# A change to a kernel

A Trainium2 kernel in raw Bass. Each change is traced through the code before it is run; then its result is given, and at the end why.

## The inputs

The reference program's inputs, by name, type and shape:

~~~text
x: float32 [4096, 256]
adj: bool [4096, 4096]
L0_gnn_masked_x: float32 [4096, 256]
L0_gnn_Wlq: float32 [256, 256]
L0_gnn_Wlk: float32 [256, 256]
L0_gnn_Wlv: float32 [256, 256]
L0_gnn_blv: float32 [256]
L0_gnn_Wgq: float32 [256, 256]
L0_gnn_Wgk: float32 [256, 256]
L0_gnn_Wgv: float32 [256, 256]
L0_gnn_bgv: float32 [256]
L0_gnn_Wes: float32 [256, 1]
L0_gnn_Wev: float32 [256, 256]
L0_gnn_bev: float32 [256]
L0_ffn_ln_g: float32 [256]
L0_ffn_ln_b: float32 [256]
L0_ffn_attn_w: float32 [256, 256]
L0_ffn_attn_b: float32 [256]
L0_ffn_gate_w: float32 [8, 256]
L0_ffn_fc1_w: float32 [8, 1024, 256]
L0_ffn_fc1_b: float32 [8, 1024]
L0_ffn_fc2_w: float32 [8, 256, 1024]
L0_ffn_fc2_b: float32 [8, 256]
L0_ffn_next_w: float32 [256, 256]
L0_ffn_next_b: float32 [256]
~~~

## The kernel

This version passes the check below. Parts that the changes do not touch are left out, as marked.

~~~python
import concourse.bass as bass
from concourse import mybir
from contextlib import ExitStack
fp32 = mybir.dt.float32
fp32r = mybir.dt.float32r
uint8 = mybir.dt.uint8
ALU = mybir.AluOpType
ACT = mybir.ActivationFunctionType
AX = mybir.AxisListType
N, D, E, HID = 4096, 256, 8, 1024
P = 128
KD = D // P
NT = N // P
CH = 512
TG = CH // P
NG = N // CH
HB = HID // P
RUN = 2 * P
# ... lines 19 to 21 left out
WLV, WEV, WATT, WNEXT = range(4)
BLOCKS = E
KT = NT
TILES = BLOCKS * KT
LEAD = 5
LAG = KT + LEAD
SLOTS = 37
AHEAD = 2
LASTS = KT - 1
VRING = 3
def wait(engine, semaphore, value):
    if isinstance(value, int) and value <= 0:
        return
    engine.wait_ge(semaphore, value)
def split_product(nc, out, lhs, rhs, start=True, stop=True):
    pairs = [(lh, rh, k, len(lhs)) for k, (lh, rh) in enumerate(zip(lhs, rhs))]
    for (l_hi, l_lo), (r_hi, r_lo), k, n in pairs:
        nc.tensor.matmul(out, l_hi, r_hi, start=start and k == 0, stop=False)
        nc.tensor.matmul(out, l_hi, r_lo, start=False, stop=False)
        last = nc.tensor.matmul(out, l_lo, r_hi, start=False, stop=stop and k == n - 1)
    return last
def gnn_moe_kernel(nc, x, mx, mxT, adj, wlqT, wlkT, wgkT, wgqT, wgv, bgv, wes, wlv, blv, wev, bev,
                   ln_g, ln_b, attn_wT, attn_b, next_wT, next_b, b1, b2, wffn, out):
    def scratch(name, shape, dt=fp32):
        return nc.dram_tensor(name, shape, dt, kind="Internal").ap()
    v_dram = scratch("v_scratch", (NT, P, 2 * D))
    q_dram = scratch("q_scratch", (BLOCKS, P, KD, CH))
    uhi_dram = scratch("uhi_scratch", (BLOCKS, P, KD, CH))
    ulo_dram = scratch("ulo_scratch", (BLOCKS, P, KD, CH))
    coef_dram = scratch("coef_scratch", (BLOCKS, P, 3, TG))
# ... lines 52 to 57 stand in the diff
            return ctx.enter_context(nc.sbuf_tensor(name, shape, dt))
        def size_of(shape, dt):
            size = mybir.dt.size(dt)
            for n in shape[1:]:
                size *= n
            return size
        def region(start, end):
            position = [start]
# ... lines 66 to 74 left out
        def sem(name):
            return ctx.enter_context(nc.semaphore(name))
        settled = {}
        def settle(engine):
            if engine.engine not in settled:
                settled[engine.engine] = sem(f"settled_{len(settled)}")
# ... lines 81 to 85 left out
        ident = sb("ident", [P, P])
        wes_b = sb("wes_b", [P, D])
        wg_b = sb("wg_b", [P, D])
        lnT_at = nc.sbuf_base
        lnT_hi = sb("lnT_hi", [P, KD, N], fp32r)
        lnT_lo = sb("lnT_lo", [P, KD, N], fp32r)
        slots_at = nc.sbuf_base
        SLOT = CH * 4
        rings_at = slots_at + SLOTS * SLOT
# ... lines 95 to 101 stand in the diff
        q_hi = rings("q_hi", [P, 2, KD, CH], fp32r)
        adj8 = rings("adj8", [P, 2, 4 * CH], uint8)
        bias = rings("bias", [P, 2, CH])
        mxt = rings("mxt", [P, D])
        gv_b = rings("gv_b", [P, D])
        bev_b = rings("bev_b", [P, D])
        flow_at = q_at + 8 * SLOT + 4 * CH * 2 + 2 * SLOT + 3 * D * 4
        p_hi = rings("p_hi", [P, 3, CH], fp32r)
# ... lines 110 to 112 left out
        uT_at = flow_at + 13 * SLOT
        uT = rings("uT", [P, KD, CH])
        uT_low = nc.alloc_sbuf_tensor_at("uT_low", [P, KD, CH], fp32r, offset=uT_at)
        kt_out = nc.alloc_sbuf_tensor_at("kt_out", [P, TG, D], fp32, offset=uT_at)
        uT_high = rings("uT_high", [P, KD, CH], fp32r)
        extras = rings("extras", [P, 2, 2, TG])
        extra_top = rings("extra_top", [P, 2, TG])
        top = rings("top", [P, 2, TG])
# ... lines 121 to 127 stand in the diff
        b2_c = rings("b2_c", [P, E * KD])
        coef4 = rings("coef4", [P, 3, TG])
        cst6 = rings("cst6", [P, TG, 6])
        cmv = rings("cmv", [P, 2, 2, 2])
        cve = rings("cve", [P, 2, 2, 2])
        crstd = rings("crstd", [P, 2, 2, 2])
        mhalf4 = rings("mhalf4", [P, 2, 2])
# ... lines 135 to 145 left out
        def under_slot(first, last):
            return region(slots_at + first * SLOT, slots_at + (last + 1) * SLOT)
# ... lines 148 to 164 left out
        before = region(flow_at, uT_at + 4 * SLOT)
# ... lines 166 to 172 left out
        x_in = [sem(f"x_in{i}") for i in range(2)]
        mg_in = [sem(f"mg_in{i}") for i in range(2)]
        wq_loaded, wg_loaded, w_loaded, rows_loaded, wlv_loaded = (
            sem(n) for n in ("wq_loaded", "wg_loaded", "w_loaded", "rows_loaded", "wlv_loaded"))
        ident_ready, consts_ready, ones_ready = sem("ident_ready"), sem("consts_ready"), sem("ones_ready")
        stats_done, mv_ready, veps_ready, rstd_ready, ln_ready = (
            sem(n) for n in ("stats_done", "mv_ready", "veps_ready", "rstd_ready", "ln_ready"))
        nmr_ready, vhi_ready, vlo_ready, v_stored, tr_done, thi_ready, tlo_ready = (
            sem(n) for n in ("nmr_ready", "vhi_ready", "vlo_ready", "v_stored", "tr_done", "thi_ready", "tlo_ready"))
        mhi_ready, mlo_ready, mlo_0_ready, q_done, q_copied, q_stored = (
            sem(n) for n in ("mhi_ready", "mlo_ready", "mlo_0_ready", "q_done", "q_copied", "q_stored"))
        qw_done, qw_ready, qwhi_ready, qwlo_ready, gw_done, gw_ready = (
            sem(n) for n in ("qw_done", "qw_ready", "qwhi_ready", "qwlo_ready", "gw_done", "gw_ready"))
        xtotal_ready, xbar_ready, xbar_added, xbar_fixed, rows_done, attc_done, attg_ready = (
            sem(n) for n in ("xtotal_ready", "xbar_ready", "xbar_added", "xbar_fixed", "rows_done",
                             "attc_done", "attg_ready"))
        wlv_ready, whi_ready, wlo_ready, w_stored, row_ready = (
            sem(n) for n in ("wlv_ready", "whi_ready", "wlo_ready", "w_stored", "row_ready"))
        q0hi_ready, attcol_ready, wes_loaded, mx0_loaded = (sem(n) for n in ("q0hi_ready", "attcol_ready", "wes_loaded", "mx0_loaded"))
        q_loaded = [sem(f"q_loaded{i}") for i in range(2)]
        adj_in = [sem(f"adj_in{i}") for i in range(2)]
        v_loaded = [sem(f"v_loaded{i}") for i in range(VRING)]
        mx_loaded, qhi_ready, qlo_ready = sem("mx_loaded"), sem("qhi_ready"), sem("qlo_ready")
        def load_queries(sp, n):
            sp.dma_start(q_raw[:, n % 2], q_dram[n]).then_inc(q_loaded[n % 2], 16)
        def load_adjacency(sp, g):
            sp.dma_start(adj8[:, g % 2], adj[g // (KT // 4), g % (KT // 4)]).then_inc(adj_in[g % 2], 16)
        def load_values(sp, i):
            sp.dma_start(v_in[:, i % VRING].bitcast(fp32),
                         v_dram[2 * i % KT:2 * i % KT + 2].rearrange("t p c -> p t c")).then_inc(v_loaded[i % VRING], 16)
# ... lines 203 to 206 left out
        u_ps = [ps(ctx, f"u_ps{k}") for k in range(KD)]
        kept_ps = ps(ctx, "kept_ps")
        mb_ps = ps(ctx, "mb_ps")
        mt_ps = ps(ctx, "mt_ps")
        tr_ps, q_ps = u_ps, [mb_ps, mt_ps]
        qw_ps, gw_ps, attc_ps = s_ps
        score_done, bias_ready, masked, kept, centred = (
# ... lines 214 to 233 stand in the diff
            return y >= LAST + 4 and y % 3 == 2
        def late_lows(y):
            return sum(is_late(i) for i in range(y))
        def freed(slot):
            return TILES - SLOTS + slot + 4
        def centred_in(t):
            y = t - LAG + AHEAD
# ... lines 241 to 247 left out
        h_ps, y_ps, zp_ps = [mb_ps, mt_ps], u_ps, kept_ps
# ... lines 249 to 290 left out
        u_loaded, mt_loaded, x_loaded, b_loaded, w_back, rows_back = (
            sem(n) for n in ("u_loaded", "mt_loaded", "x_loaded", "b_loaded", "w_back", "rows_back"))
        w_late = sem("w_late")
        raw_in = [sem(f"raw_in{i}") for i in range(4)]
        out_stored = [sem(f"out_stored{i}") for i in range(2)]
        (ehi_ready, elo_ready, mthi_ready, mtlo_ready, ktg_ready, kt_ready, kt_stored, kt_loaded,
         proj_done, comb_ready, vp_taken, resm_ready, x1_ready) = (sem(n) for n in (
             "ehi_ready", "elo_ready", "mthi_ready", "mtlo_ready", "ktg_ready", "kt_ready", "kt_stored", "kt_loaded",
             "proj_done", "comb_ready", "vp_taken", "resm_ready", "x1_ready"))
        (half_ready, cst_done, cmv_ready, cve_ready, crstd_ready, xn_ready, xf_ready, nt_done, nthi_ready, ntlo_ready,
         att_done, xft_done, xaf_ready, xa_ready, xthi_ready, xtlo_ready) = (sem(n) for n in (
             "half_ready", "cst_done", "cmv_ready", "cve_ready", "crstd_ready", "xn_ready", "xf_ready", "nt_done",
             "nthi_ready", "ntlo_ready", "att_done", "xft_done", "xaf_ready", "xa_ready", "xthi_ready", "xtlo_ready"))
        (fc1_done, gelu_done, hhi_ready, hlo_ready, y_half_done, fc2_done, y_ready, yhi_ready, ylo_ready, z_done, zt_ready, zg_ready,
         o_ready, x1_saved, x1_moved) = (sem(n) for n in (
             "fc1_done", "gelu_done", "hhi_ready", "hlo_ready", "y_half_done", "fc2_done", "y_ready", "yhi_ready", "ylo_ready",
             "z_done", "zt_ready", "zg_ready", "o_ready", "x1_saved", "x1_moved"))
        def last_layer_bank(e, m):
            return h_ps[0] if e == E - 1 and m == 1 else zp_ps
# ... lines 310 to 315 stand in the diff
                def load_results(n):
                    sp.dma_start(uT_hi[:, :, :].bitcast(fp32), uhi_dram[n]).then_inc(u_loaded, 16)
                    sp.dma_start(uT_lo[:, :, :].bitcast(fp32), ulo_dram[n]).then_inc(u_loaded, 16)
                    sp.dma_start(coef4[:, :, :], coef_dram[n]).then_inc(u_loaded, 16)
                    sp.dma_start(kt[:, :, :], kt_dram[n]).then_inc(kt_loaded, 16)
                def load_inputs(n):
                    load_turned(n)
# ... lines 323 to 432 left out
                    group(g)
                sp.wait_ge(q_stored, 16 * (NG - 1))
                load_queries(sp, 1)
                load_masked_rows(sp, 1, 0)
                sp.wait_ge(v_stored, 16 * NG)
                sp.wait_ge(q_done, 2 * NG)
                for i in range(VRING):
# ... lines 440 to 446 stand in the diff
                        load_adjacency(sp, t // 4 + 1)
                    i = (t - LAG + 4) // 2
                    if (t - LAG) % 2 == 0 and VRING <= i < TILES // 2:
                        sp.wait_ge(pv_done, 2 * i - 4)
                        load_values(sp, i)
                    first_loads(t)
                    if k == 1 and 1 <= n < BLOCKS - 1:
                        sp.wait_ge(score_done, KT * n)
                        load_queries(sp, n + 1)
                    if k in (7, 13, 19, 25) and n < BLOCKS:
                        m = 4 * n + (k - 7) // 6 + 1
# ... lines 458 to 473 stand in the diff
                for i in range(4):
                    load_weights(1, i)
                for e in range(E + 1):
                    if e + 2 < E:
                        load_tokens(e + 2)
                    if e > 0:
                        store(e - 1)
                    if e < E:
                        sp.wait_ge(x1_saved, 16 * e + 16)
                        if e == 0:
                            sp.wait_ge(kt_ready, 4 * BLOCKS)
                            sp.dma_start(kt_dram[BLOCKS - 1], kt_out[:, :, :]).then_inc(kt_stored, 16)
                            sp.wait_ge(kt_stored, 16 * BLOCKS)
                            sp.wait_ge(u_stored, 32 * BLOCKS)
# ... lines 488 to 495 left out
                sp.wait_ge(u_stored, 32 * BLOCKS)
                sp.wait_ge(coef_stored, 16 * BLOCKS)
# ... lines 498 to 500 left out
            def _(pool):
                def bias_of(t):
# ... lines 503 to 506 left out
                    nc.gpsimd.tensor_scalar(bias[:, t % 2], adj8[:, t // 4 % 2, t % 4 * CH:(t % 4 + 1) * CH], -MASKED, MASKED,
                                            ALU.mult, ALU.add).then_inc(bias_ready, 1)
                def low_weight(y):
                    pool.wait_ge(phi_ready, y + 1)
                    pool.wait_ge(pall_ready, y + 1)
                    wait(pool, pv_done, y - 1)
                    nc.gpsimd.tensor_tensor(out=p_lo[:, y % 2], in0=p_all[:, y % 2], in1=p_hi[:, y % 3].bitcast(fp32),
                                            op=ALU.subtract).then_inc(plo_ready, 1)
                def low_queries(n, k):
                    pool.wait_ge(qhi_ready, n)
                    nc.gpsimd.tensor_tensor(out=q_lo[:, n % 2, k], in0=q_raw[:, n % 2, k], in1=q_hi[:, n % 2, k].bitcast(fp32),
# ... lines 518 to 524 stand in the diff
                    pool.wait_ge(cmv_ready, 4 * n + 2 * q + 2)
                    nc.gpsimd.tensor_scalar(cve[:, q, 0], cmv[:, q, :, 1], EPS, 0.0, ALU.add, ALU.add).then_inc(cve_ready, 1)
                    nc.gpsimd.tensor_scalar(cve[:, q, 1], cmv[:, q, :, 1], 1.0 + EPS, EPS * EPS, ALU.mult, ALU.add).then_inc(cve_ready, 1)
                    pool.wait_ge(cve_ready, 4 * n + 2 * q + 2)
                    nc.gpsimd.tensor_tensor(out=crstd[:, q], in0=cve[:, q], in1=mhalf4[:, :, :], op=ALU.pow).then_inc(crstd_ready, 1)
                def low_weights(e, j):
                    pool.wait_ge(ehi_ready, 8 * e + j + 1)
                    nc.gpsimd.tensor_tensor(out=e_lo[:, j], in0=raw[:, j], in1=e_hi[:, j].bitcast(fp32), op=ALU.subtract).then_inc(elo_ready, 1)
# ... lines 533 to 538 left out
                def output(e, m):
# ... lines 540 to 542 left out
                    nc.gpsimd.tensor_tensor(out=o4[:, m], in0=zg[:, m], in1=x1_here[:, 2 * m:2 * m + 2], op=ALU.add).then_inc(o_ready, 1)
# ... lines 544 to 550 left out
                def reciprocal_deviation(g):
                    pool.wait_ge(mv_ready, 4 * g + 4)
                    nc.gpsimd.tensor_scalar(veps[:, :], mv[:, g % 2, :, 1], EPS, 0.0, ALU.add, ALU.add).then_inc(veps_ready, 1)
# ... lines 554 to 569 left out
                nc.gpsimd.memset(ident[:, :], 0.0).then_inc(ident_ready, 1)
                pool.wait_ge(ident_ready, 1)
                nc.gpsimd.affine_select(out=ident[:, :], in_=ident[:, :], compare_op=ALU.not_equal, fill=1.0, base=0,
# ... lines 573 to 603 left out
                        bias_of(t + 5)
                for t in range(KT, STEPS):
                    n, k = divmod(t, KT)
                    if t > 0 and t + 1 < TILES:
                        bias_of(t + 1)
                    y = t - LAG + AHEAD
                    if 0 <= y < TILES and not is_late(y):
                        low_weight(y)
# ... lines 612 to 618 stand in the diff
                low_weights(0, 3)
                low_weights(0, 4)
                low_masked(1)
                for d in range(KD):
                    low_result(BLOCKS - 1, d)
                for e in range(E):
                    n = e + 1
                    for j in range(HB - WLEFT, HB):
# ... lines 627 to 645 left out
            def _(dve):
                def centre(y):
                    n, k = divmod(y, KT)
                    if k == 0:
                        dve.wait_ge(spread_done, n + 1)
                    dve.wait_ge(masked, y + 1)
                    nc.vector.tensor_tensor(scores[:, y % SLOTS], scores[:, y % SLOTS], mb_ps[:, :], ALU.subtract).then_inc(centred, 1)
                def mask(t):
# ... lines 654 to 664 left out
                    nc.vector.tensor_tensor(scores[:, t % SLOTS], s_ps[t % 3][:, :], bias[:, t % 2], ALU.add).then_inc(masked, 1)
                def keep(t):
                    n, k = divmod(t, KT)
                    if k == 0:
                        return
                    dve.wait_ge(masked, t + 1)
                    if k == 1:
# ... lines 672 to 690 stand in the diff
                                                   op0=ALU.mult, op1=ALU.add, accum_out=extras[:, n % 2, 0, j:j + 1]).then_inc(extra_dotted, 1)
                    dve.wait_ge(extra_dotted, 8 * n + 2 * j + 1)
                    nc.vector.tensor_tensor_reduce(out=mt_ps[:, D:2 * D], in0=mxt[:, :], in1=wes_b[:, :], scale=1.0 / SCALE, scalar=0.0,
# ... lines 694 to 702 stand in the diff
                def take_second(n):
                    dve.wait_ge(pv_done, KT * n + KT)
                    if n == 0:
                        dve.wait_ge(q_stored, 16 * (NG - 1))
                    wait(dve, kt_stored, 16 * n)
                    wait(dve, u_stored, 32 * n)
                    nc.vector.tensor_copy(uT[:, 1], u_ps[1][:, :]).then_inc(u1_copied, 1)
                def shares(n):
# ... lines 711 to 718 stand in the diff
                    dve.wait_ge(coef_ready, 3 * n + 1)
                    for r in range(2):
                        nc.vector.tensor_tensor(coefs[:, 1 + r], extra_exp[:, n % 2, r], coefs[:, 0], ALU.mult).then_inc(coef_ready, 1)
                def late_low(y):
                    dve.wait_ge(phi_ready, y + 1)
                    dve.wait_ge(pall_ready, y + 1)
                    wait(dve, pv_done, y - 1)
# ... lines 726 to 728 left out
                def extra_rows(n):
                    for tt in range(TG):
                        dve.wait_ge(ktg_ready, 4 * n + tt + 1)
                        nc.vector.scalar_tensor_tensor(out=kt_out[:, tt], in0=bev_b[:, :], scalar=coefs[:, 2, tt:tt + 1], in1=kt_out[:, tt],
                                                       op0=ALU.mult, op1=ALU.add).then_inc(kt_ready, 1)
                def combine(n, tt):
# ... lines 735 to 739 left out
                    nc.vector.scalar_tensor_tensor(out=comb[:, tt % 2], in0=bank[:, D:2 * D], scalar=coef4[:, 2, tt:tt + 1],
                                                   in1=kt[:, tt], op0=ALU.mult, op1=ALU.add).then_inc(comb_ready, 1)
                    dve.wait_ge(comb_ready, 4 * n + tt + 1)
                    nc.vector.scalar_tensor_tensor(out=res[:, tt], in0=bank[:, 0:D], scalar=coef4[:, 0, tt:tt + 1],
                                                   in1=comb[:, tt % 2], op0=ALU.mult, op1=ALU.add).then_inc(vp_taken, 1)
                def residual(n, q):
# ... lines 746 to 751 left out
                    nc.vector.tensor_tensor(x1_next[:, tiles], resm[:, :, :], x4[:, tiles], ALU.add).then_inc(x1_ready, 1)
# ... lines 753 to 770 left out
                def attended(n, q):
# ... lines 772 to 774 left out
                    nc.vector.tensor_tensor(bank[:, :], bank[:, :], xa[:, q, :], ALU.add).then_inc(xa_ready, 1)
# ... lines 776 to 779 left out
                def last_bias(e, m):
# ... lines 781 to 784 left out
                    for s in range(2):
                        nc.vector.tensor_tensor(zt[:, m, s], last_layer_bank(e, m)[:, s * D:(s + 1) * D], nextb_b[:, :], ALU.add).then_inc(zt_ready, 1)
# ... lines 787 to 813 left out
                def expert(e):
                    n = e + 1
                    for j in range(HB):
# ... lines 817 to 819 left out
                            attended(n, 0)
                            low_normed(n, 1)
                        if n < E and j == 6:
                            low_input(n, 0)
                        if n < E and j == 7:
                            attended(n, 1)
                        dve.wait_ge(hhi_ready, 8 * e + j + 1)
# ... lines 827 to 833 stand in the diff
                        if n < E:
                            if j == 0:
                                combine(n, 0)
                                combine(n, 1)
                                residual(n, 0)
                                moments(n, 0)
                            if j == 1:
# ... lines 841 to 871 left out
                def first_extra(j, row, out, scale, kind, count):
                    nc.vector.tensor_tensor_reduce(out=out, in0=mx0[:, j], in1=row[:, :], scale=scale, scalar=0.0,
                                                   op0=ALU.mult, op1=ALU.add, accum_out=extras[:, 0, kind, j:j + 1]).then_inc(extra_dotted, 1)
# ... lines 875 to 886 left out
                for g in range(NG + 1):
# ... lines 888 to 893 left out
                    if g == NG:
                        dve.wait_ge(thi_ready, 2 * NG)
                        nc.vector.tensor_reduce(xtotal[:, :], xsum[:, :, :], AX.X, ALU.add).then_inc(xtotal_ready, 1)
# ... lines 897 to 900 left out
                    for i in range(4):
# ... lines 902 to 906 left out
                        if i == 1 and g == NG:
                            dve.wait_ge(xbar_added, 1)
                            nc.vector.tensor_scalar(xbar_c[0:1, 0], mb_ps[0:1, 0:P], -1.0, 1.0, ALU.mult, ALU.add).then_inc(xbar_fixed, 1)
                        if i == 2 and g + 1 < NG:
                            low_masked_half(g + 1)
                    if g == 0:
# ... lines 913 to 917 left out
                        nc.vector.tensor_tensor(attc_c[:, :], attc_ps[:, 0:KD], attnb_c[:, :], ALU.add).then_inc(attcol_ready, 1)
# ... lines 919 to 931 left out
                nc.vector.tensor_copy(wg_b[:, :], mt_ps[:, D:2 * D]).then_inc(row_ready, 1)
                nc.vector.tensor_tensor(gv_b[:, :], mt_ps[:, 0:D], gv_b[:, :], ALU.add).then_inc(row_ready, 1)
                dve.wait_ge(row_ready, 1)
                for j in range(TG):
                    first_extra(j, wg_b, mb_ps[:, j % 2 * D:(j % 2 + 1) * D], 1.0, 0, TG + j + 1)
                top_extra(0)
                for t in range(KT, STEPS):
                    n, k = divmod(t, KT)
                    ended = ends_block(t)
                    if ended is not None:
                        take_second(ended)
                    y = t - LAG + AHEAD - 1
# ... lines 944 to 965 stand in the diff
                take_second(BLOCKS - 1)
                for e in range(E):
                    expert(e)
                for m in range(2):
                    last_bias(E - 1, m)
                for m in range(2):
                    dve.wait_ge(zg_ready, 2 * (E - 1) + m + 1)
                    dve.wait_ge(out_stored[m], 16 * (E - 1))
                    dve.wait_ge(x1_moved, 16 * E)
                    nc.vector.tensor_tensor(o4[:, m], zg[:, m], x1_here[:, 2 * m:2 * m + 2], ALU.add).then_inc(o_ready, 1)
            @block.scalar
            def _(act):
                def exponentials(y):
                    act.wait_ge(centred, y + 1)
# ... lines 980 to 990 left out
                def take_first(n):
                    act.wait_ge(pv_done, KT * n + KT)
# ... lines 993 to 996 left out
                    nc.scalar.activation(uT[:, 0], u_ps[0][:, :], ACT.Copy).then_inc(u0_copied, 1)
                def high_result(n):
                    if n == 0:
                        act.wait_ge(extra_dotted, 2 * TG)
                    act.wait_ge(u0_copied, n + 1)
                    act.wait_ge(u1_copied, n + 1)
                    nc.scalar.activation(uT_high[:, :, :], uT[:, :, :], ACT.Copy).then_inc(uhigh_ready, 1)
# ... lines 1004 to 1012 left out
                def scaled_rows(n):
                    act.wait_ge(coef_ready, 3 * n + 3)
                    act.wait_ge(u_stored, 32 * n + 32)
                    for tt in range(TG):
                        nc.scalar.activation(kt_out[:, tt], gv_b[:, :], ACT.Copy, scale=coefs[:, 1, tt:tt + 1]).then_inc(ktg_ready, 1)
# ... lines 1018 to 1057 left out
                def expert(e):
                    n = e + 1
                    for j in range(HB):
# ... lines 1061 to 1066 left out
                        if e == j == 0:
                            high_masked(1)
                            high_result(BLOCKS - 1)
# ... lines 1070 to 1089 left out
                        if e == 0 and j == 6:
                            scaled_rows(BLOCKS - 1)
# ... lines 1092 to 1101 left out
                def normalise(g):
# ... lines 1103 to 1106 left out
                    for j in range(TG):
                        last = nc.scalar.activation(lnf[:, j, 1:D], xg[:, g % 2, j, 1:D], ACT.Identity, scale=rstd[:, g % 2, j:j + 1],
                                                    bias=nmr[:, g % 2, j:j + 1])
                    last.then_inc(ln_ready, 1)
# ... lines 1111 to 1157 left out
                for t in range(KT, STEPS):
                    n, k = divmod(t, KT)
                    ended = ends_block(t)
                    if ended is not None:
                        take_first(ended)
                    y = t - LAG + AHEAD
                    if 0 <= y < TILES:
                        exponentials(y)
                    if n > 0 and k == 5 and n <= BLOCKS:
                        extra_weights(n - 1)
                    if k == 9 and n + 1 < BLOCKS:
                        high_queries(n + 1)
# ... lines 1170 to 1176 stand in the diff
                nc.scalar.activation(table_in[:, :], ident[:, 0:1], ACT.Gelu)
                take_first(BLOCKS - 1)
                high_weights(0, 3)
                high_weights(0, 4)
                act.wait_ge(b_loaded, 32)
                for e in range(E):
                    expert(e)
# ... lines 1184 to 1186 left out
            def _(pe):
                def score(t):
                    n, k = divmod(t, KT)
# ... lines 1190 to 1195 left out
                def weigh(x):
                    n, k = divmod(x, KT)
                    i = x // 2
                    if k == 0:
                        wait(pe, u0_copied, n)
# ... lines 1201 to 1207 left out
                            nc.tensor.matmul(u_ps[d][:, :], v_in[:, i % VRING, x % 2, at:at + P], p_hi[:, x % 3],
                                             start=k == 0 and part == 0, stop=False)
                    if is_late(x):
                        pe.wait_ge(late_low_ready, late_lows(x + 1))
                    else:
                        pe.wait_ge(plo_ready, x + 1 - late_lows(x + 1))
                    for d in range(KD):
# ... lines 1215 to 1240 stand in the diff
                    if n == tt == 0:
                        pe.wait_ge(masked, TILES)
                        pe.wait_ge(w_back, 32)
                    if tt == 0:
                        pe.wait_ge(u_loaded, 48 * n + 48)
                        pe.wait_ge(mtlo_ready, n + 1)
                        wait(pe, xtlo_ready, 2 * n)
                    elif tt == 1:
# ... lines 1249 to 1257 left out
                def turn(bank, tiles, q):
                    for k in range(KD):
                        for s in range(2):
                            last = nc.tensor.transpose(bank[:, k * RUN + s * P:k * RUN + (s + 1) * P],
                                                       tiles[:, 2 * q + s, k * P:(k + 1) * P], ident[:, :])
                    return last
# ... lines 1264 to 1277 left out
                def attend(n, q):
# ... lines 1279 to 1285 left out
                    for m in range(KD):
                        ms = slice(m * P, (m + 1) * P)
                        last = split_product(nc, (ap_ps, vp_ps)[q][:, m * RUN:(m + 1) * RUN], parts(w_hi, w_lo, WATT, ms),
                                             [(nT_hi[:, k], nT_lo[:, k]) for k in range(KD)])
                    last.then_inc(att_done, 1)
                def first_layer(e, j):
                    pe.wait_ge(elo_ready, 8 * e + j + 1)
                    if j == 0:
# ... lines 1294 to 1301 stand in the diff
                                  [(xT_hi[:, e % 2, k], xT_lo[:, e % 2, k]) for k in range(KD)]).then_inc(fc1_done, 1)
                def second_layer(e, j):
                    pe.wait_ge(hlo_ready, 8 * e + j + 1)
                    if j == 0:
                        wait(pe, y_ready, 2 * e)
                    for k in range(KD):
                        ks = slice(D + k * P, D + (k + 1) * P)
                        last = split_product(nc, y_ps[k][:, :], [(e_hi[:, j, ks], e_lo[:, j, ks])],
                                             [(h_hi[:, j % HR], h_lo[:, j % HR])], start=j == 0, stop=j == HB - 1)
                        if j == HB - 1 and k == 0:
                            last.then_inc(y_half_done, 1)
                    last.then_inc(fc2_done, 1)
                def last_layer(e, m):
# ... lines 1315 to 1319 left out
                    if bank is zp_ps:
                        wait(pe, zt_ready, 4 * e + 2 * m)
                    for s in range(2):
                        ts = slice((2 * m + s) * P, (2 * m + s + 1) * P)
                        last = split_product(nc, bank[:, s * D:(s + 1) * D],
                                             [(y_hi[:, k, ts], y_lo[:, k, ts]) for k in range(KD)],
                                             parts(w_hi, w_lo, WNEXT, slice(None)))
                    last.then_inc(z_done, 1)
# ... lines 1328 to 1338 left out
                    if i == 19:
                        attend(0, 0)
                        turn_normed(0, 1)
                    if i == 23:
                        attend(0, 1)
                        turn_first(0, 1)
                def expert(e):
# ... lines 1346 to 1353 stand in the diff
                            last_layer(e - 1, j // 2)
                        if n < E:
                            if j == 0:
                                project(n, 0)
                                project(n, 1)
                            if j == 1:
                                project(n, 2)
# ... lines 1361 to 1372 left out
                def fold(out, done):
                    for m in range(KD):
                        for k in range(KD):
                            last = nc.tensor.matmul(out[:, m * D:(m + 1) * D], wq_in[:, 0, k, m * P:(m + 1) * P], wq_in[:, 1, k, :],
                                                    start=k == 0, stop=k == KD - 1)
                    last.then_inc(done, 1)
                def turn_keys(g):
                    pe.wait_ge(ln_ready, g + 1)
                    wait(pe, tlo_ready, 2 * g)
                    for k in range(KD):
                        for j in range(TG):
                            last = nc.tensor.transpose(tr_ps[k][:, j * P:(j + 1) * P], lnf[:, j, k * P:(k + 1) * P], ident[:, :])
                        last.then_inc(tr_done, 1)
# ... lines 1386 to 1397 left out
                for g in range(NG + 1):
# ... lines 1399 to 1401 left out
                    if g == 0:
# ... lines 1403 to 1409 left out
                        for m in range(KD):
                            for k in range(KD):
                                last = nc.tensor.matmul(attc_ps[:, m:m + 1], w_all[:, WATT, k, m * P:(m + 1) * P], lnb[:, k:k + 1],
                                                        start=k == 0, stop=k == KD - 1)
                        last.then_inc(attc_done, 1)
# ... lines 1415 to 1417 left out
                    if g > 0:
# ... lines 1419 to 1424 left out
                        if g == NG:
                            pe.wait_ge(xbar_ready, 2)
                            pe.wait_ge(q_copied, 2 * NG - 2)
                            for k in range(KD):
                                last = nc.tensor.matmul(mb_ps[:, 0:P], ones[:, :], xbar_c[:, k], start=k == 0, stop=k == KD - 1)
                            last.then_inc(xbar_added, 1)
# ... lines 1431 to 1433 left out
                pe.wait_ge(xbar_fixed, 1)
                for n, w in enumerate((wgv_in, wq_in[:, 0])):
                    for k in range(KD):
                        last = nc.tensor.matmul(mt_ps[:, n * D:(n + 1) * D], xbar_c[:, k], w[:, k, :],
                                                start=k == 0, stop=k == KD - 1)
                last.then_inc(rows_done, 1)
                for t in range(KT, STEPS):
# ... lines 1441 to 1455 stand in the diff
                for m in range(2):
                    last_layer(E - 1, m)
def kernel(**inputs):
    import numpy as np
    import concourse.bacc as bacc
    from concourse.bass_utils import run_bass_kernel_spmd
    def g(name):
# ... lines 1463 to 1467 left out
    adj = g("adj").reshape(2, E, RUN, KT, P).transpose(1, 3, 4, 0, 2).reshape(E, KT // 4, 4, P, CH).transpose(0, 1, 3, 2, 4).reshape(E, KT // 4, P, 4 * CH)
# ... lines 1469 to 1487 left out
~~~

## The check

Each version is built for the chip and then run in the instruction-level simulator with its race detector on. The run must end, and the outputs must be finite and agree with the reference within bounds. A version can fail by a data race, a semaphore race, a deadlock, NaN or inf, wrong values, a read of memory that it has not written, or a refusal by the build. The simulator fills memory that was never written with NaN and refuses most reads of bytes that still belong to an earlier tile.

## Change 1, to the kernel above

~~~diff
--- before.py
+++ after.py
@@ -52,6 +52,7 @@
     whi_dram = scratch("whi_scratch", (P, 4, KD, D))
     wlo_dram = scratch("wlo_scratch", (P, 4, KD, D))
     kt_dram = scratch("kt_scratch", (BLOCKS, P, TG, D))
+    sum_dram = scratch("sum_scratch", (BLOCKS, CH))
     ctx = ExitStack()
     with ctx:
         def sb(name, shape, dt=fp32):
@@ -95,7 +96,7 @@
         scores = nc.alloc_sbuf_tensor_at("scores", [P, SLOTS, CH], fp32, offset=slots_at)
         rings = region(rings_at, nc.sbuf_usable_end)
         top_keys = rings("top_keys", [P, CH])
-        top_spread = rings("top_spread", [P, TG, P])
+        top_spread = rings("top_spread", [P, CH])
         q_at = rings_at + 2 * SLOT
         q_raw = rings("q_raw", [P, 2, KD, CH])
         q_lo = nc.alloc_sbuf_tensor_at("q_lo", [P, 2, KD, CH], fp32r, offset=q_at)
@@ -121,7 +122,10 @@
         extra_gap = rings("extra_gap", [P, 2, TG])
         extra_exp = rings("extra_exp", [P, 2, 2, TG])
         coefs = rings("coefs", [P, 6, TG])
-        den, extra_sum, local_top = coefs[:, 3], coefs[:, 4], coefs[:, 5]
+        den, extra_sum = coefs[:, 3], coefs[:, 4]
+        sums = rings("sums", [P, 2, TG])
+        quarters = rings("quarters", [P, TG + 1, KT // 2])
+        block_top = rings("block_top", [P, KT // 2])
         attc_c = rings("attc_c", [P, KD])
         attnb_c = rings("attnb_c", [P, KD])
         b1_c = rings("b1_c", [P, E * HB])
@@ -214,20 +218,19 @@
             sem(n) for n in ("score_done", "bias_ready", "masked", "kept", "centred"))
         phi_ready, pall_ready, plo_ready, pv_done = (sem(n) for n in ("phi_ready", "pall_ready", "plo_ready", "pv_done"))
         late_low_ready = sem("late_low_ready")
-        turned, local_ready, top_ready, spread_ready, spread_done = (
-            sem(n) for n in ("turned", "local_ready", "top_ready", "spread_ready", "spread_done"))
+        turned, quarter_ready, extra_laid, quarters_laid, quarter_top, top_copied, top_ready, spread_ready, spread_done = (
+            sem(n) for n in ("turned", "quarter_ready", "extra_laid", "quarters_laid", "quarter_top", "top_copied",
+                             "top_ready", "spread_ready", "spread_done"))
         extra_dotted, extra_topped, gap_ready, extra_exped = (
             sem(n) for n in ("extra_dotted", "extra_topped", "gap_ready", "extra_exped"))
         u0_copied, u1_copied, uhigh_ready, ulow_ready, u_stored = (
             sem(n) for n in ("u0_copied", "u1_copied", "uhigh_ready", "ulow_ready", "u_stored"))
-        sum_done, gsum_ready, den_ready, rden_ready, coef_ready, coef_stored = (
-            sem(n) for n in ("sum_done", "gsum_ready", "den_ready", "rden_ready", "coef_ready", "coef_stored"))
+        row_stored, sums_loaded, gsum_ready, den_ready, rden_ready, coef_ready, coef_stored = (
+            sem(n) for n in ("row_stored", "sums_loaded", "gsum_ready", "den_ready", "rden_ready", "coef_ready", "coef_stored"))
         STEPS = TILES + LAG
         def ends_block(t):
             x = t - LAG
             return x // KT - 1 if x >= KT and x % KT == 0 else None
-        def sum_bank(n):
-            return kept_ps if n == BLOCKS - 1 else mt_ps
         LAST = TILES - KT
         FREED = TILES - SLOTS + 3
         def is_late(y):
@@ -310,6 +313,13 @@
         with nc.Block() as block:
             @block.sync
             def _(sp):
+                def store_sums(n):
+                    sp.wait_ge(u0_copied, n + 1)
+                    sp.dma_start(sum_dram[n:n + 1], uT[0:1, 0, :]).then_inc(row_stored, 16)
+                def load_sums(n):
+                    sp.wait_ge(row_stored, 16 * n + 16)
+                    wait(sp, den_ready, n - 1)
+                    sp.dma_start(sums[:, n % 2], sum_dram[n].rearrange("(t p) -> p t", p=P), allow_slow_non_contiguous=True).then_inc(sums_loaded, 16)
                 def load_weights(e, i):
                     wait(sp, elo_ready, 8 * e - 6 + 2 * i)
                     sp.dma_start(raw[:, 2 * i:2 * i + 2], wffn[e, :, 2 * i:2 * i + 2]).then_inc(raw_in[i], 16)
@@ -440,7 +450,7 @@
                     load_values(sp, i)
                 sp.dma_start(b1_c[:, :], b1).then_inc(b_loaded, 16)
                 sp.dma_start(b2_c[:, :], b2).then_inc(b_loaded, 16)
-                for t in range(KT, STEPS + 8):
+                for t in range(KT, STEPS + 9):
                     n, k = divmod(t, KT)
                     if t % 4 == 0 and 2 <= t // 4 + 1 < TILES // 4:
                         sp.wait_ge(bias_ready, t)
@@ -458,16 +468,22 @@
                         if m < 4 * BLOCKS:
                             sp.wait_ge(extra_dotted, 2 * m)
                             load_masked_rows(sp, m // 4, m % 4)
+                    ended = ends_block(t - 1)
+                    if ended is not None:
+                        store_sums(ended)
                     ended = ends_block(t - 3)
+                    if ended is not None:
+                        load_sums(ended)
+                    ended = ends_block(t - 6)
                     if ended is not None:
                         sp.wait_ge(ulow_ready, 2 * ended + 2)
                         sp.dma_start(uhi_dram[ended], uT_high[:, :, :].bitcast(fp32)).then_inc(u_stored, 16)
                         sp.dma_start(ulo_dram[ended], uT_low[:, :, :].bitcast(fp32)).then_inc(u_stored, 16)
-                    ended = ends_block(t - 6)
+                    ended = ends_block(t - 8)
                     if ended is not None:
                         sp.wait_ge(coef_ready, 3 * ended + 3)
                         sp.dma_start(coef_dram[ended], coefs[:, 0:3]).then_inc(coef_stored, 16)
-                    ended = ends_block(t - 20)
+                    ended = ends_block(t - 22)
                     if ended is not None and ended < BLOCKS - 1:
                         sp.wait_ge(kt_ready, 4 * ended + 4)
                         sp.dma_start(kt_dram[ended], kt_out[:, :, :]).then_inc(kt_stored, 16)
@@ -518,7 +534,7 @@
                                             op=ALU.subtract).then_inc(qlo_ready, 1)
                 def low_result(n, k):
                     pool.wait_ge(uhigh_ready, n + 1)
-                    pool.wait_ge(sum_done, n + 1)
+                    pool.wait_ge(row_stored, 16 * n + 16)
                     nc.gpsimd.tensor_tensor(out=uT_low[:, k], in0=uT[:, k], in1=uT_high[:, k].bitcast(fp32),
                                             op=ALU.subtract).then_inc(ulow_ready, 1)
                 def deviations(n, q):
@@ -612,7 +628,7 @@
                     if k in (10, 11) and n + 1 < BLOCKS:
                         low_queries(n + 1, k - 10)
                     for d in range(KD):
-                        ended = ends_block(t - 1 - d)
+                        ended = ends_block(t - 3 - d)
                         if ended is not None:
                             low_result(ended, d)
                     beside(t - LAG - LAST)
@@ -672,19 +688,33 @@
                         nc.vector.tensor_tensor(kept_ps[:, :], scores[:, (t - 1) % SLOTS], scores[:, t % SLOTS], ALU.max).then_inc(kept, 1)
                         return
                     dve.wait_ge(kept, LASTS * n + k - 1)
-                    if k == LASTS:
-                        wait(dve, turned, n)
                     nc.vector.tensor_tensor(top_keys[:, :] if k == LASTS else kept_ps[:, :], kept_ps[:, :], scores[:, t % SLOTS],
                                             ALU.max).then_inc(kept, 1)
-                def pick_top(n):
+                def fold_tops(n):
+                    dve.wait_ge(kept, LASTS * n + LASTS)
+                    nc.vector.transpose(mt_ps[:, :], top_keys[:, :]).then_inc(turned, 1)
+                    for a in range(TG):
+                        nc.vector.tensor_copy(quarters[0:32, TG, a::TG], extra_top[32 * a:32 * a + 32, n % 2, :]).then_inc(extra_laid, 1)
                     dve.wait_ge(turned, n + 1)
-                    nc.vector.tensor_reduce(local_top, mt_ps[:, :].rearrange("p (t q) -> p t q", t=TG), AX.X, ALU.max).then_inc(local_ready, 1)
-                    dve.wait_ge(local_ready, n + 1)
-                    dve.wait_ge(extra_topped, n + 1)
-                    nc.vector.tensor_tensor(top[:, n % 2], local_top, extra_top[:, n % 2], ALU.max).then_inc(top_ready, 1)
-                    dve.wait_ge(top_ready, n + 1)
-                    wait(dve, spread_done, n)
-                    nc.vector.tensor_copy(top_spread[:, :, :], top[:, n % 2, :].unsqueeze(2).to_broadcast([P, TG, P])).then_inc(spread_ready, 1)
+                    nc.vector.tensor_reduce(quarters[:, 0], mt_ps[:, :].rearrange("p (b j) -> p b j", j=32), AX.X, ALU.max).then_inc(quarter_ready, 1)
+                    dve.wait_ge(quarter_ready, n + 1)
+                    for a in range(1, TG):
+                        nc.vector.tensor_copy(quarters[0:32, a], quarters[32 * a:32 * a + 32, 0]).then_inc(quarters_laid, 1)
+                    dve.wait_ge(quarters_laid, 3 * n + 3)
+                    dve.wait_ge(extra_laid, 4 * n + 4)
+                    nc.vector.tensor_reduce(block_top[0:32, :], quarters[0:32, :, :].rearrange("p a b -> p b a"), AX.X, ALU.max).then_inc(quarter_top, 1)
+                def spread_tops(n):
+                    dve.wait_ge(quarter_top, n + 1)
+                    for a in range(1, TG):
+                        nc.vector.tensor_copy(block_top[32 * a:32 * a + 32, :], block_top[0:32, :]).then_inc(top_copied, 1)
+                    dve.wait_ge(top_copied, 3 * n + 3)
+                    nc.vector.tensor_copy(top_spread[:, :].rearrange("p (b j) -> p b j", j=32),
+                                          block_top[:, :].unsqueeze(2).to_broadcast([P, KT // 2, 32])).then_inc(spread_ready, 1)
+                    for a in range(TG):
+                        nc.vector.tensor_copy(top[32 * a:32 * a + 32, n % 2, :], block_top[32 * a:32 * a + 32, a::TG]).then_inc(top_ready, 1)
+                    dve.wait_ge(spread_ready, n + 1)
+                    wait(dve, centred, KT * n)
+                    nc.vector.transpose(mb_ps[:, :], top_spread[:, :]).then_inc(spread_done, 1)
                 def extra_scores(n, j):
                     dve.wait_ge(mx_loaded, 16 * (4 * (n - 1) + j) + 16)
                     nc.vector.tensor_tensor_reduce(out=mt_ps[:, D:2 * D], in0=mxt[:, :], in1=wg_b[:, :], scale=1.0, scalar=0.0,
@@ -694,9 +724,10 @@
                                                    op0=ALU.mult, op1=ALU.add, accum_out=extras[:, n % 2, 1, j:j + 1]).then_inc(extra_dotted, 1)
                 def top_extra(n):
                     dve.wait_ge(extra_dotted, 8 * n + 8)
+                    wait(dve, extra_laid, 4 * n - 4)
                     nc.vector.tensor_tensor(extra_top[:, n % 2], extras[:, n % 2, 0], extras[:, n % 2, 1], ALU.max).then_inc(extra_topped, 1)
                 def gap_extra(n):
-                    dve.wait_ge(top_ready, n + 1)
+                    dve.wait_ge(top_ready, 4 * n + 4)
                     wait(dve, extra_exped, n)
                     for r in range(2):
                         nc.vector.tensor_tensor(extra_gap[:, r], extras[:, n % 2, r], top[:, n % 2], ALU.subtract).then_inc(gap_ready, 1)
@@ -711,8 +742,8 @@
                     dve.wait_ge(extra_exped, n + 1)
                     nc.vector.tensor_tensor(extra_sum, extra_exp[:, n % 2, 0], extra_exp[:, n % 2, 1], ALU.add).then_inc(gsum_ready, 1)
                     dve.wait_ge(gsum_ready, n + 1)
-                    dve.wait_ge(sum_done, n + 1)
-                    nc.vector.tensor_tensor(den, sum_bank(n)[:, 0:TG], extra_sum, ALU.add).then_inc(den_ready, 1)
+                    dve.wait_ge(sums_loaded, 16 * n + 16)
+                    nc.vector.tensor_tensor(den, sums[:, n % 2], extra_sum, ALU.add).then_inc(den_ready, 1)
                     dve.wait_ge(den_ready, n + 1)
                     wait(dve, coef_stored, 16 * n)
                     nc.vector.reciprocal(coefs[:, 0], den).then_inc(coef_ready, 1)
@@ -827,7 +858,7 @@
                         low(h_lo[:, j % HR], hf[:, j % HR], h_hi[:, j % HR], hlo_ready)
                         if e > 0 and j in (1, 3):
                             last_bias(e - 1, j // 2)
-                        if e == 0 and j == 0:
+                        if e == 0 and j == 1:
                             shares(BLOCKS - 1)
                         if e == 0 and j == 7:
                             extra_rows(BLOCKS - 1)
@@ -944,22 +975,24 @@
                     if 0 <= y < TILES and is_late(y):
                         late_low(y)
                     if n > 0 and k == 1 and n <= BLOCKS:
-                        pick_top(n - 1)
+                        fold_tops(n - 1)
                     for y in centred_in(t):
                         centre(y)
                     if t < TILES:
                         mask(t)
                         keep(t)
+                    if n > 0 and k == 2 and n <= BLOCKS:
+                        spread_tops(n - 1)
                     if n > 0 and k == 4 and n <= BLOCKS:
                         gap_extra(n - 1)
                     if n < BLOCKS and k in (6, 12, 18, 24):
                         extra_scores(n, (k - 6) // 6)
                         if k == 24:
                             top_extra(n)
-                    ended = ends_block(t - 4)
+                    ended = ends_block(t - 6)
                     if ended is not None:
                         shares(ended)
-                    ended = ends_block(t - 17)
+                    ended = ends_block(t - 19)
                     if ended is not None:
                         extra_rows(ended)
                     beside(t - LAG - LAST)
@@ -1170,7 +1203,7 @@
                     ended = ends_block(t - 1)
                     if ended is not None:
                         high_result(ended)
-                    ended = ends_block(t - 14)
+                    ended = ends_block(t - 16)
                     if ended is not None:
                         scaled_rows(ended)
                     beside(t - LAG - LAST)
@@ -1215,26 +1248,6 @@
                         last = nc.tensor.matmul(u_ps[d][:, :], v_in[:, i % VRING, x % 2, d * P:(d + 1) * P], p_lo[:, x % 2],
                                                 start=False, stop=k == LASTS)
                     last.then_inc(pv_done, 1)
-                def turn_tops(n):
-                    pe.wait_ge(kept, LASTS * n + LASTS)
-                    if n == 0:
-                        pe.wait_ge(row_ready, 2)
-                    wait(pe, den_ready, n - 1)
-                    for j in range(TG):
-                        last = nc.tensor.transpose(mt_ps[:, j * P:(j + 1) * P], top_keys[:, j * P:(j + 1) * P], ident[:, :])
-                    last.then_inc(turned, 1)
-                def spread_tops(n):
-                    pe.wait_ge(spread_ready, n + 1)
-                    wait(pe, centred, KT * n)
-                    for j in range(TG):
-                        last = nc.tensor.transpose(mb_ps[:, j * P:(j + 1) * P], top_spread[:, j], ident[:, :])
-                    last.then_inc(spread_done, 1)
-                def add_up(n):
-                    pe.wait_ge(u0_copied, n + 1)
-                    pe.wait_ge(top_ready, min(n + 2, BLOCKS))
-                    for j in range(TG):
-                        last = nc.tensor.matmul(sum_bank(n)[:, j:j + 1], uT[0:1, 0, j * P:(j + 1) * P], ident[0:1, 0:1], start=True, stop=True)
-                    last.then_inc(sum_done, 1)
                 def parts(hi, lo, index, what):
                     return [(hi[:, index, k, what], lo[:, index, k, what]) for k in range(KD)]
                 def project(n, tt):
@@ -1294,8 +1307,6 @@
                         pe.wait_ge(xtlo_ready, 2 * e + 2)
                     if e == 0 and j == 0:
                         pe.wait_ge(centred, TILES)
-                    if e == 0 and j == 1:
-                        pe.wait_ge(den_ready, BLOCKS - 1)
                     wait(pe, gelu_done, 8 * e + j - 1)
                     split_product(nc, h_ps[j % 2][:, :],
                                   [(e_hi[:, j, k * P:(k + 1) * P], e_lo[:, j, k * P:(k + 1) * P]) for k in range(KD)],
@@ -1346,8 +1357,6 @@
                     n = e + 1
                     for j in range(HB):
                         first_layer(e, j)
-                        if e == 0 and j == 1:
-                            add_up(BLOCKS - 1)
                         if 1 < j < HB - 1:
                             second_layer(e, j - 2)
                         if e > 0 and j in (1, 3):
@@ -1441,15 +1450,8 @@
                     n, k = divmod(t, KT)
                     if t < TILES:
                         score(t)
-                    if n > 0 and k == 0 and n <= BLOCKS:
-                        turn_tops(n - 1)
-                    if n > 0 and k == 2 and n <= BLOCKS:
-                        spread_tops(n - 1)
                     if t >= LAG:
                         weigh(t - LAG)
-                    ended = ends_block(t)
-                    if ended is not None:
-                        add_up(ended)
                     beside(t - LAG - LAST)
                 for e in range(E):
                     expert(e)
~~~

### Trace

1. The diff, hunk by hunk.
- Adds `sum_dram` (8, 512).
- `top_spread` goes from [P, 4, 128] to [P, 512], the same 2048 bytes.
- `local_top` goes. `sums` (32 B), `quarters` (5·16·4 = 320 B) and `block_top` (64 B) are new.
- New semaphores: `quarter_ready`, `extra_laid`, `quarters_laid`, `quarter_top`, `top_copied`, `row_stored`, `sums_loaded`. `sum_bank` is removed.
- SP gains `store_sums` and `load_sums`. Its stores move from t-3/6/20 to t-6/8/22, and its loop ends at STEPS+9.
- Pool `low_result` waits `row_stored` and moves to t-3-d.
- DVE: `keep` loses its `turned` wait; `pick_top` becomes `fold_tops` (k=1) and `spread_tops` (k=2). `top_extra`, `gap_extra` and `shares` get new waits; `shares` and `extra_rows` move later.
- ACT: `scaled_rows` moves to t-16.
- PE: `turn_tops`, `spread_tops`, `add_up` and the `den_ready` wait in `first_layer` are removed.

2. Does the block transpose give the right tops? KT=32, so b runs 0..15. `mt_ps[32a+i, 32b+j]` = `top_keys[32a+j, 32b+i]`. The reduce over j leaves the maximum of key quarter a for token 32b+i. `quarters[0:32, a]` collects a=1..3 beside a=0. Plane 4 receives `extra_top[32a+i, t]` at column b=4t+a, token 128t+32a+i, which is 32b+i. All five planes agree, and all 80 columns on partitions 0..31 are written before the reduce.

3. The spread: `top_spread[32a+j, 32b+i]` = `block_top[j, b]`, for every i. Transposed, `mb_ps[32a+i, 32b+j]` = `block_top[j, b]`, the top of token 32b+j on all partitions. `top[32a+i, t]` takes b=4t+a, which is again the right token. Values hold.

4. Operand legality. The Trainium skill's Vector engine page gives DVE a transpose in 32×32 blocks only, which is the form used here. The copies start at partitions 0, 32, 64 and 96 with one input tensor. PSUM outputs are fp32. The added space is 416 bytes, and the full total cannot be formed.

5. Sums. `store_sums(n)` waits `u0_copied` n+1 and sends `uT[0:1, 0, :]`. `load_sums(n)` waits `row_stored` 16n+16, so at the last block 128. Slot n%2 is reused only after `den_ready` n-1, the addition that read block n-2. `shares` waits `sums_loaded` 16n+16. Token 128t+p lands at [p, t], as `den` needs. Row stores are one per block and each is awaited before the next, so no partial count is mistaken.

6. Does `uT` change under the row store? `low_result` waits `row_stored`; the store of `uT_low`, which overlays that region, waits `ulow_ready`; `take_second(n+1)` waits `u_stored`. `take_first`'s own waits are left out. Pool writes to `uT_low` come after the row store, so that path is ordered.

7. SP tail: block 7 ends at x=256, so t-8-37=256 gives t=301, and STEPS+9=302 includes it. Its wait is `coef_ready` 24, from `shares(7)` at e=0, j=1. `scaled_rows(7)` at j=6 follows that. `load_sums(7)` at t=296 precedes the `ulow` wait at t=299. No cycle appears in the printed lines.

8. Removed PE waits. `first_layer(0,1)` writes `mt_ps`; `fold_tops(7)` read it earlier. At j=0 PE waits `centred` 256, whose first member of block 7 waits `spread_done` 8, itself behind the fold. PE's work in `beside` begins after `weigh(224)`, whose low weight depends on `centred` and so on the same spread. That closes the bank question as far as printed.

9. Order within DVE: `spread_tops(n)` runs at t=32n+34 after the `centred_in` loop and waits `centred` 32n. With y=t-35 that loop has reached y=32n-1, exactly enough. Block n's first centre is at t=32n+35. The body of `centred_in` is partly left out, so an earlier start cannot be judged.

10. The `turned` wait removed from `keep` protected `top_keys`. Now DVE reads it itself and `fold_tops` waits `turned` n+1 before any later overwrite. Closed. `mt_ps` in `fold_tops(0)`: the gate and value rows were read before `extra_dotted` 8 was reached, and `top_extra(0)` waits that.

11. Who orders `extra_top` before `fold_tops`? `pick_top` had `dve.wait_ge(extra_topped, n + 1)`. That line is removed, and neither `fold_tops` nor `spread_tops` has it. The copies `quarters[0:32, TG, a::TG]` from `extra_top[32 * a:32 * a + 32, n % 2, :]` come after only `kept` 31n+31.

12. Middle block, n=3: `top_extra(3)` is at t=120, and the last `keep` is at t=127, later in the DVE queue. The wait `kept` 124 is met by an instruction behind the producer, so it can cover the write on this strict FIFO engine.

13. Block 0 differs. Its 32 tiles are kept before the loop `for t in range(KT, STEPS)`, since that loop starts at t=32 and `keep(32)` returns at k=0. `top_extra(0)` stands directly before that loop. With block 0 kept inside the preceding g loop, `kept` 31 is reached before `top_extra(0)` is issued. The g loop body is partly left out, but a keep of block 0 after `top_extra(0)` has no printed call.

14. The DVE stream is then `top_extra(0)`, `mask(32)`, the transpose, and the copy of `extra_top[0:32, 0]`. The `turned` wait comes only after the four copies. `top_extra`'s `extra_laid` wait is the opposite direction, reader before rewrite. `mask`'s waits are partly hidden, but its natural partners, score 33 and bias 33, do not follow from `extra_topped`.

15. Is queue order enough? The Vector engine page of the Trainium skill says the DRAIN does not make a same-engine read-after-write safe, and also that one intervening DVE op removes the stale read it measured. So values may well come out right, yet no printed wait ahead of the copies covers the completion. This code waits for its own same-engine results elsewhere, such as `quarter_ready` and `quarters_laid`.

16. Weighing: the values, the sums path and the bank reuse hold. The one open access is the read of `extra_top` in `fold_tops(0)`, unordered with `top_extra(0)` once `extra_topped` is no longer awaited. It lies on every schedule and comes early, so a data race report is the forecast. The remaining doubt is a hidden wait, or credit given for the two instructions between.

Verdict before the run: it fails with a data race (chance of passing: 36 in 100).

### Result

The version failed with a data race.

~~~text
RaceCondition: Single-core race (core 0)
READ(extra_top_69) without proper synchronization with prior op WRITE(extra_top_69) which is DVE instruction #192, but this READ is only synchronized with DVE instructions through #191.
Prior Instruction I-3423 : DVE TensorTensor wait:S[extra_dotted]>=8 out=[dt.float32@extra_top_69_set:[[8, 128], [1, 4]]] in=[dt.float32@extras_68_set:[[16, 128], [1, 4]], dt.float32@extras_68_set+4:[[16, 128], [1, 4]]] op=AluOpType.max  update:S[extra_topped]++1
Current Instruction I-3431 : DVE TensorCopy out=[dt.float32@quarters_75_set+64:[[80, 32], [4, 4]]] in=[dt.float32@extra_top_69_set:[[8, 32], [1, 4]]]  update:S[extra_laid]++1
~~~

## Trying a fix

Steps 11, 13 and 16 found it. Instruction #192, I-3423, is `top_extra(0)`; I-3431 is the first copy in `fold_tops(0)`, covered only through #191. A repair can restore the `extra_topped` wait of the removed `pick_top`, ahead of all four copies.

~~~diff
--- before.py
+++ after.py
@@ -694,4 +694,5 @@
                     dve.wait_ge(kept, LASTS * n + LASTS)
                     nc.vector.transpose(mt_ps[:, :], top_keys[:, :]).then_inc(turned, 1)
+                    dve.wait_ge(extra_topped, n + 1)
                     for a in range(TG):
                         nc.vector.tensor_copy(quarters[0:32, TG, a::TG], extra_top[32 * a:32 * a + 32, n % 2, :]).then_inc(extra_laid, 1)
~~~

`top_extra` raises `extra_topped` once per block and stands earlier in the DVE queue than the fold of the same block, so the count n + 1 covers the write and cannot deadlock. No space is added. The other new DVE reads each have a printed wait. The remaining risk is a fault behind this first report, in the row store, the PSUM banks freed of PE waits, or left-out lines; a pass is more likely. Chance of passing: 80 in 100.

The patched version passed the check.

The run confirms that this wait was the only thing the check still lacked; the patched version was not run on a chip. It cures the fault: each `extra_top` read now follows its producer's count. For later blocks the count is likely met already, and no part of the change is given up. The pass covers the row store and the freed banks only as one program, so no hunk is proven alone.

## Why change 1 failed

The deciding rule, shown by the message and matched by the Trainium skill's Vector engine page, is that program order on DVE does not make a read-after-write synchronized. Before the change, `pick_top` awaited the producer's own count before it read `extra_top`, so block 0 needed no help from `kept`.

The same page reports that one intervening DVE op removed the stale read it measured. `mask(32)`'s tensor_tensor and the transpose stand between, so a chip would likely read correctly, though that is a measurement of other instruction pairs, not a guarantee (not run).

The trace in hindsight. Steps 11 to 14 decided it, and they hold. Recounted: 416 added bytes, `kept` 124 for n=3, t=301 as the last SP trip, `spread_tops(n)` at t=32n+34, and `centred` 32n. Step 13 inferred the block 0 keeps from left-out lines and step 14 allowed for hidden waits in `mask`; the message settles that neither covers the write. It also settles step 15: the checker gives no credit for intervening instructions. The patched version drew no complaint on the sums path or the bank reuse.

To carry over. When a rewritten helper drops a wait, even one for its own engine's result, check that a remaining wait still covers each input's producer. Check the first block separately, because a prologue may issue the producer after the instruction that meets the remaining wait.
